# A change to a kernel

A Trainium2 kernel in Tile for eight cores. Each change is traced through the code before it is run; then its result is given, and at the end why.

## The reference

~~~python
import numpy as np
import jax
import jax.numpy as jnp
def _softmax(x, axis=-1):
    return jax.nn.softmax(x, axis=axis)
def _gelu(x):
    return jax.nn.gelu(x, approximate=True)
def _silu(x):
    return jax.nn.silu(x)
def _sigmoid(x):
    return jax.nn.sigmoid(x)
def _layernorm(x, axis=-1, eps=1e-5):
    m = jnp.mean(x, axis=axis, keepdims=True)
    v = jnp.var(x, axis=axis, keepdims=True)
    return (x - m) / jnp.sqrt(v + eps)
def _scatter_add(tgt, idx, src, axis=0):
    return tgt.at[idx].add(src)
def _segment_sum(src, seg, n):
    return jax.ops.segment_sum(src, seg, n)
kernel_name = 'mk_conv_seq_d2_conv_nchw128_168794'
def setup_float32(seed: int = 0):
    np.random.seed(seed)
    _w = jnp.asarray
    def _rec_inputs():
        import jax
        import jax.numpy as jnp
        _gk = jax.random.key(0)
        x = -0.0005207 + 1.001 * jax.random.normal(jax.random.fold_in(_gk, 1), (4, 128, 64, 64), jnp.float32)
        return x
    x = _rec_inputs()
    def _L0_conv_setup():
        import jax, jax.numpy as jnp
        import numpy as np
        key = jax.random.key(0)
        ks = jax.random.split(key, 9)
        B, C, IC, H, W = (4, 128, 64, 64, 64)
        s = 0.05
        return {'x': jax.random.normal(ks[0], (B, C, H, W), dtype=jnp.float32), 'g_w': jax.random.normal(ks[1], (IC, C), dtype=jnp.float32) * s, 'g_b': jax.random.normal(ks[2], (IC,), dtype=jnp.float32) * s, 'theta_w': jax.random.normal(ks[3], (IC, C), dtype=jnp.float32) * s, 'theta_b': jax.random.normal(ks[4], (IC,), dtype=jnp.float32) * s, 'phi_w': jax.random.normal(ks[5], (IC, C), dtype=jnp.float32) * s, 'phi_b': jax.random.normal(ks[6], (IC,), dtype=jnp.float32) * s, 'W_w': jax.random.normal(ks[7], (C, IC), dtype=jnp.float32) * s, 'W_b': jax.random.normal(ks[8], (C,), dtype=jnp.float32) * s}
    _L0_conv_all = _L0_conv_setup()
    _L0_conv_in = {k: v for k, v in _L0_conv_all.items() if k in ('g_w', 'g_b', 'theta_w', 'theta_b', 'phi_w', 'phi_b', 'W_w', 'W_b', )}
    del _L0_conv_all
    def _L1_conv_setup():
        import jax, jax.numpy as jnp
        import numpy as np
        B, C, H, W = (8, 128, 64, 64)
        key = jax.random.key(0)
        ks = jax.random.split(key, 7)
        s = 1.0 / np.sqrt(C)
        return {'x': jax.random.normal(ks[0], (B, C, H, W), dtype=jnp.float32), 'Wq': jax.random.normal(ks[1], (C, C), dtype=jnp.float32) * s, 'bq': jax.random.normal(ks[2], (C,), dtype=jnp.float32) * 0.01, 'Wk': jax.random.normal(ks[3], (C, C), dtype=jnp.float32) * s, 'bk': jax.random.normal(ks[4], (C,), dtype=jnp.float32) * 0.01, 'Wv': jax.random.normal(ks[5], (C, C), dtype=jnp.float32) * s, 'bv': jax.random.normal(ks[6], (C,), dtype=jnp.float32) * 0.01}
    _L1_conv_all = _L1_conv_setup()
    _L1_conv_in = {k: v for k, v in _L1_conv_all.items() if k in ('Wq', 'bq', 'Wk', 'bk', 'Wv', 'bv', )}
    del _L1_conv_all
    return {
        "x": x,
        "L0_conv_g_w": _L0_conv_in["g_w"],
        "L0_conv_g_b": _L0_conv_in["g_b"],
        "L0_conv_theta_w": _L0_conv_in["theta_w"],
        "L0_conv_theta_b": _L0_conv_in["theta_b"],
        "L0_conv_phi_w": _L0_conv_in["phi_w"],
        "L0_conv_phi_b": _L0_conv_in["phi_b"],
        "L0_conv_W_w": _L0_conv_in["W_w"],
        "L0_conv_W_b": _L0_conv_in["W_b"],
        "L1_conv_Wq": _L1_conv_in["Wq"],
        "L1_conv_bq": _L1_conv_in["bq"],
        "L1_conv_Wk": _L1_conv_in["Wk"],
        "L1_conv_bk": _L1_conv_in["bk"],
        "L1_conv_Wv": _L1_conv_in["Wv"],
        "L1_conv_bv": _L1_conv_in["bv"],
    }
def reference_float32(x, L0_conv_g_w, L0_conv_g_b, L0_conv_theta_w, L0_conv_theta_b, L0_conv_phi_w, L0_conv_phi_b, L0_conv_W_w, L0_conv_W_b, L1_conv_Wq, L1_conv_bq, L1_conv_Wk, L1_conv_bk, L1_conv_Wv, L1_conv_bv):
    import jax
    import jax.numpy as jnp
    def _L0_conv_ref(x, g_w, g_b, theta_w, theta_b, phi_w, phi_b, W_w, W_b):
        import jax, jax.numpy as jnp
        import numpy as np
        B, C, H, Wd = x.shape
        N = H * Wd
        xf = x.reshape(B, C, N)
        g_x = jnp.einsum('ic,bcn->bni', g_w, xf) + g_b
        theta_x = jnp.einsum('ic,bcn->bni', theta_w, xf) + theta_b
        phi_x = jnp.einsum('ic,bcn->bin', phi_w, xf) + phi_b[None, :, None]
        f = jnp.einsum('bni,bim->bnm', theta_x, phi_x)
        f_div_C = jax.nn.softmax(f, axis=-1)
        y = jnp.einsum('bnm,bmi->bni', f_div_C, g_x)
        y = y.transpose(0, 2, 1)
        W_y = jnp.einsum('ci,bin->bcn', W_w, y) + W_b[None, :, None]
        return (W_y + xf).reshape(B, C, H, Wd)
    def _L1_conv_ref(x, Wq, bq, Wk, bk, Wv, bv):
        import jax, jax.numpy as jnp
        import numpy as np
        B, C, H, W = (8, 128, 64, 64)
        b, c, h, w = x.shape
        n = h * w
        scale = 1.0 / jnp.sqrt(jnp.asarray(c, x.dtype))
        xf = x.reshape(b, c, n)
        q = jnp.einsum('oc,bcn->bno', Wq, xf) + bq
        k = jnp.einsum('oc,bcn->bcn', Wk, xf) + bk[None, :, None]
        v = jnp.einsum('oc,bcn->bno', Wv, xf) + bv
        attn = jax.nn.softmax(jnp.einsum('bnc,bcm->bnm', q, k) * scale, axis=-1)
        out = jnp.einsum('bnm,bmc->bnc', attn, v)
        return x + out.transpose(0, 2, 1).reshape(b, c, h, w)
    def _gn(v, G=32, eps=1e-5):
        B_, C_, H_, W_ = v.shape
        g = v.reshape(B_, G, C_ // G, H_, W_)
        m = jnp.mean(g, axis=(2, 3, 4), keepdims=True)
        s = jnp.var(g, axis=(2, 3, 4), keepdims=True)
        return ((g - m) / jnp.sqrt(s + eps)).reshape(v.shape)
    def _ln_c(v, eps=1e-6):
        m = jnp.mean(v, axis=1, keepdims=True)
        s = jnp.var(v, axis=1, keepdims=True)
        return (v - m) / jnp.sqrt(s + eps)
    def _ln_t(v, eps=1e-5):
        m = jnp.mean(v, axis=-1, keepdims=True)
        s = jnp.var(v, axis=-1, keepdims=True)
        return (v - m) / jnp.sqrt(s + eps)
    def _to_tokens(v):
        B_, C_, H_, W_ = v.shape
        return v.reshape(B_, C_, H_ * W_).transpose(0, 2, 1)
    def _from_tokens(t, like):
        B_, C_, H_, W_ = like.shape
        return t.transpose(0, 2, 1).reshape(B_, C_, H_, W_)
    x = _L0_conv_ref(x, L0_conv_g_w, L0_conv_g_b, L0_conv_theta_w, L0_conv_theta_b, L0_conv_phi_w, L0_conv_phi_b, L0_conv_W_w, L0_conv_W_b)
    x = _L1_conv_ref(x, L1_conv_Wq, L1_conv_bq, L1_conv_Wk, L1_conv_bk, L1_conv_Wv, L1_conv_bv)
    return x
_drawn_inputs = setup_float32
def setup_float32(seed=0):
    import zlib
    import numpy as np
    out = dict(_drawn_inputs(seed))
    spreads = {}
    factors = {'L0_conv_theta_b': 5.541,
     'L0_conv_phi_b': 64.0,
     'L1_conv_bq': 64.0,
     'L1_conv_bk': 64.0,
     'L1_conv_bv': 5.367}
    for name, (base, spread) in spreads.items():
        noise = np.random.default_rng([zlib.crc32(name.encode()), seed]).standard_normal(out[name].shape)
        drawn = base * np.exp(spread * noise) if base else spread * noise
        out[name] = jnp.asarray(drawn.astype(out[name].dtype))
    for name, factor in factors.items():
        out[name] = (out[name] * factor).astype(out[name].dtype)
    return out
def setup_inputs():
    return {k: jnp.asarray(v).astype(jnp.bfloat16) for k, v in setup_float32(0).items()}
def reference(**inputs):
    out = reference_float32(**{k: v.astype(jnp.float32) for k, v in inputs.items()})
    return jax.tree.map(lambda v: v.astype(jnp.bfloat16), out)
~~~

## The kernel

This version passes the check below.

~~~python
import concourse.bass as bass
import concourse.tile as tile
from concourse import mybir
from concourse.libnrt import (
    TRN2_NUM_CORES_PER_NODE,
    PhysicalAddress,
    get_dma_mask_from_physical,
    logical_to_physical_core_id,
)
import numpy as np
import ml_dtypes
BF = mybir.dt.bfloat16
F32 = mybir.dt.float32
ALU = mybir.AluOpType
ACTF = mybir.ActivationFunctionType
ET = mybir.EngineType
NODE = TRN2_NUM_CORES_PER_NODE
def input_shard_spec():
    return {}
def _same_map():
    a = [logical_to_physical_core_id(l, 0, trn_type="TRN2") for l in range(NODE)]
    b = [logical_to_physical_core_id(l, 1, trn_type="TRN2") for l in range(NODE)]
    return a == b
def _peer(arm, rank):
    lg = arm.logical - arm.logical % 8 + rank
    ph = logical_to_physical_core_id(lg, arm.node_id_4 & 1, trn_type="TRN2")
    pa = PhysicalAddress.from_phys(ph)
    return pa.rid, pa.pnc, get_dma_mask_from_physical(arm.pa.phys, ph)
def kernel(tc: tile.TileContext, ins: dict, outs: list) -> None:
    nc = tc.nc
    from contextlib import ExitStack
    with ExitStack() as st:
        _body(tc, nc, ins, outs[0], st)
def _body(tc, nc, ins, out, st):
    cst = st.enter_context(tc.sbuf_pool(name="cst", bufs=1))
    ppool = st.enter_context(tc.sbuf_pool(name="pp", bufs=6))
    wk = st.enter_context(tc.sbuf_pool(name="wk", bufs=2))
    ps_pool = st.enter_context(tc.psum_pool(name="ps", bufs=3))
    acc_pool = st.enter_context(tc.psum_pool(name="acc", bufs=1))
    def T(shape, dt, name):
        return cst.tile(shape, dt, name=name)
    idt = nc.inline_tensor(np.eye(128, dtype=ml_dtypes.bfloat16), name="idt")
    ident = T([128, 128], BF, "ident")
    wnat = T([128, 3, 128], BF, "wnat")
    wn0 = T([64, 3, 128], BF, "wn0")
    wwn = T([128, 128], BF, "wwn")
    warm = T([128, 512], BF, "warm")
    nc.vector.memset(warm[:], 1.0)
    nc.scalar.dma_start(out=ident[:], in_=idt[:, :])
    nc.sync.dma_start(out=wn0[:, 0, :], in_=ins["L0_conv_theta_w"][:, :])
    nc.scalar.dma_start(out=wn0[:, 1, :], in_=ins["L0_conv_phi_w"][:, :])
    pid = nc.sync.partition_id()
    xv = ins["x"].rearrange("b c (h y) w -> c b h (y w)", h=2)
    b_, h_ = pid // 2, pid % 2
    o_ = 1 - h_
    xo0 = T([128, 512], BF, "xo0")
    xoR = T([128, 3, 512], BF, "xoR")
    xtA = T([128, 4, 512], BF, "xtA")
    def ldx(dst, hh, a, n):
        nc.sync.dma_start(out=dst.rearrange("p (a b t) -> p a b t", a=1, b=1),
                          in_=xv[:, bass.ds(b_, 1), bass.ds(hh, 1), a:a + n])
    ldx(xo0[:], h_, 0, 512)
    ldx(xoR[:].rearrange("p a t -> p (a t)"), h_, 512, 1536)
    ldx(xtA[:].rearrange("p a t -> p (a t)"), o_, 0, 2048)
    xo = [xo0[:]] + [xoR[:, j, :] for j in range(3)]
    xs = xo + [xtA[:, j, :] for j in range(4)]
    thb = T([128, 1], BF, "thb")
    gb = T([128, 2], BF, "gb")
    wb = T([128, 1], BF, "wb")
    bq = T([128, 1], BF, "bq")
    bv = T([128, 1], BF, "bv")
    def col(name):
        return ins[name].rearrange("(p o) -> p o", o=1)
    nc.gpsimd.dma_start(out=thb[0:64, :], in_=col("L0_conv_theta_b"))
    nc.gpsimd.dma_start(out=thb[64:128, :], in_=col("L0_conv_theta_b"))
    nc.scalar.dma_start(out=wn0[:, 2, :], in_=ins["L0_conv_g_w"][:, :])
    g = [T([128, 4, 66], BF, f"g{j}") for j in range(8)]
    v = [T([128, 4, 130], BF, f"v{j}") for j in range(8)]
    for j in range(8):
        nc.gpsimd.memset(g[j][:, :, 64:66], 1.0)
    nc.gpsimd.memset(gb[:], 0.0)
    for j in range(8):
        nc.gpsimd.memset(v[j][:, :, 128:130], 1.0)
    nc.sync.dma_start(out=wwn[:, 0:64], in_=ins["L0_conv_W_w"][:, :])
    nc.sync.dma_start(out=wwn[:, 64:128], in_=ins["L0_conv_W_w"][:, :])
    nc.sync.dma_start(out=wnat[:, 0, :], in_=ins["L1_conv_Wq"][:, :])
    nc.sync.dma_start(out=wnat[:, 1, :], in_=ins["L1_conv_Wv"][:, :])
    nc.sync.dma_start(out=wnat[:, 2, :], in_=ins["L1_conv_Wk"][:, :])
    nc.sync.dma_start(out=gb[0:64, 0:1], in_=col("L0_conv_g_b"))
    nc.sync.dma_start(out=wb[:], in_=col("L0_conv_W_b"))
    nc.sync.dma_start(out=bq[:], in_=col("L1_conv_bq"))
    nc.sync.dma_start(out=bv[:], in_=col("L1_conv_bv"))
    ones = T([128, 2], BF, "ones")
    nc.vector.memset(ones[:], 1.0)
    NB = 8
    x1o = [T([128, 512], BF, f"x1o{j}") for j in range(4)]
    x1t = [T([128, 512], BF, f"x1t{j}") for j in range(4)]
    rbuf = [T([128, 8, 256], BF, f"rbuf{j}") for j in range(NB)]
    for j in range(NB):
        nc.gpsimd.memset(rbuf[j][:].rearrange("p a t -> p (a t)").bitcast(F32), 0.0)
    coll = st.enter_context(
        tc.collective(
            replica_groups=[list(range(8))],
            shared_outs=[t[:] for t in x1t + rbuf],
            sems=4 + NB,
        )
    )
    arms = NODE if _same_map() else 4 * NODE
    def bits(m):
        return bin(m).count("1")
    def send_x1(j):
        for arm in tc.SwitchCoreId([ET.Pool], n=arms):
            r = arm.logical % 8
            rid, pnc, mask = _peer(arm, r ^ 1)
            coll.remote_dma_fused([
                bass.RemoteDMATransfer(
                    dma_engine_mask=mask, srcs=[x1o[j][:]],
                    dsts=[bass.Dst(x1t[j][:], rid=rid, pnc=pnc, write_sem=coll.sems[j].sem)],
                )
            ])
            coll.wait_inc(coll.sems[j], bits(mask), acquire=[x1t[j][:]])
    def send_out(j):
        for arm in tc.SwitchCoreId([ET.Pool], n=arms):
            r = arm.logical % 8
            if r:
                rid, pnc, mask = _peer(arm, 0)
                coll.remote_dma_fused([
                    bass.RemoteDMATransfer(
                        dma_engine_mask=mask, srcs=[rbuf[j][:, 0, :]],
                        dsts=[bass.Dst(rbuf[j][:, r, :], rid=rid, pnc=pnc, write_sem=coll.sems[4 + j].sem)],
                    )
                ])
            else:
                me = arm.pa.phys
                lg0 = arm.logical
                tot = 0
                for o in range(1, 8):
                    po = logical_to_physical_core_id(lg0 + o, arm.node_id_4 & 1, trn_type="TRN2")
                    tot += bits(get_dma_mask_from_physical(po, me))
                coll.wait_inc(coll.sems[4 + j], tot, acquire=[rbuf[j][:]])
    def PS(name):
        return ps_pool.tile([128, 1024], F32, name="ps", tag="ps")
    def AB(k):
        return acc_pool.tile([128, 512], F32, name=f"acc{k}", tag=f"acc{k}")
    wT = T([128, 3, 128], BF, "wT")
    wT1 = T([128, 2, 128], BF, "wT1")
    wwT = T([128, 2, 128], BF, "wwT")
    wbt = T([128, 1], F32, "wbt")
    ksc = T([128, 1], F32, "ksc")
    bqf = T([128, 1], F32, "bqf")
    def warmup(n):
        p = AB(0)
        for k in range(n):
            nc.tensor.matmul(p[:], warm[:, 0:128], warm[:], start=True, stop=True)
    def prep0():
        warmup(9)
        pw = [ps_pool.tile([128, 16, 128], BF, name="pw", tag="ps") for _ in range(2)]
        for k in range(2):
            for d in range(2):
                nc.tensor.transpose(pw[k][:, 0, d * 64:d * 64 + 64], wn0[:, k, :], ident[0:64, 0:64])
        nc.vector.tensor_copy(wT[:, 0, :], pw[0][:, 0, :])
        nc.scalar.copy(wT[:, 1, :], pw[1][:, 0, :])
        warmup(2)
    def prep_g():
        pg = ps_pool.tile([128, 16, 128], BF, name="pg", tag="ps")
        nc.tensor.transpose(pg[:, 0, 0:64], wn0[:, 2, :], ident[0:64, 0:64])
        nc.vector.tensor_copy(wT[:, 2, 0:64], pg[:, 0, 0:64])
    def prep1():
        pw2 = ps_pool.tile([128, 16, 128], BF, name="pw2", tag="ps")
        for k in range(2):
            nc.tensor.transpose(pw2[:, k, :], wnat[:, k, :], ident[:])
        nc.tensor.transpose(pw2[:, 2, :], wwn[:], ident[:])
        nc.vector.memset(wwT[:], 0.0)
        nc.vector.tensor_copy(wT1[:], pw2[:, 0:2, :])
        nc.vector.tensor_copy(wwT[0:64, 0, :], pw2[0:64, 2, :])
        nc.vector.tensor_copy(wwT[64:128, 1, :], pw2[64:128, 2, :])
    def prep2():
        pw3 = PS("pw3")
        nc.tensor.matmul(pw3[:, 0:2], wwT[:, 0, :], gb[:], start=True, stop=False, skip_group_check=True)
        nc.tensor.matmul(pw3[:, 4:6], wnat[:, 2, :], ones[:], start=False, stop=True, skip_group_check=True)
        nc.vector.tensor_scalar(wbt[:], pw3[:, 0:1], wb[:], None, op0=ALU.add)
        nc.vector.tensor_scalar(ksc[:], pw3[:, 4:5], float(128.0 ** -0.5), None, op0=ALU.mult)
        nc.vector.tensor_copy(bqf[:], bq[:])
    th = [T([128, 512], BF, f"th{j}") for j in range(4)]
    ph = [T([128, 512], BF, f"ph{j}") for j in range(8)]
    q1 = [T([128, 512], BF, f"q1{j}") for j in range(4)]
    x1s = x1o + x1t
    def first():
        p = PS("p")
        nc.tensor.matmul(p[:, 0:512], wT[:, 0, :], xo[0], start=True, stop=True)
        nc.vector.tensor_scalar(th[0][:], p[:, 0:512], thb[:], None, op0=ALU.add)
        p = PS("p")
        nc.tensor.matmul(p[:, 0:512], wT[:, 1, :], xo[0], start=True, stop=True)
        nc.scalar.copy(ph[0][:], p[:, 0:512])
    def proj_theta(j):
        p = PS("p")
        nc.tensor.matmul(p[:, 0:512], wT[:, 0, :], xo[j], start=True, stop=True)
        nc.vector.tensor_scalar(th[j][:], p[:, 0:512], thb[:], None, op0=ALU.add)
    def proj_kv(j, phi=True):
        p = PS("p")
        if phi:
            nc.tensor.matmul(p[:, 0:512], wT[:, 1, :], xs[j], start=True, stop=True)
        for k in range(4):
            nc.tensor.matmul(p[:, 512 + 64 * k:576 + 64 * k], xs[j][:, k * 128:(k + 1) * 128],
                             wT[:, 2, 0:64], start=(k == 0), stop=(k == 3), skip_group_check=True)
        if phi:
            nc.vector.tensor_copy(ph[j][:], p[:, 0:512])
        nc.vector.tensor_copy(g[j][:, :, 0:64], p[:, 512:768].rearrange("p (k i) -> p k i", k=4))
    G = []
    seg_first, seg_last, seg_kind, bank = set(), set(), {}, {}
    l0n = [0] * 4
    def A(n, qb):
        for _ in range(n):
            G.append(("0", qb, l0n[qb]))
            l0n[qb] += 1
    nseg = {}
    seg_no = [0]
    def B(qq, *chs, start=True, end=True):
        for k, ch in enumerate(chs):
            i = len(G)
            G.append(("1", qq, ch))
            if k == 0 and start:
                seg_first.add(i)
                seg_no[0] += 1
            bank[i] = seg_no[0] % 2 if qq >= 6 or 3 in chs else 1
            if k == len(chs) - 1 and end:
                seg_last.add(i)
                seg_kind[i] = nseg.get(qq, 0)
                nseg[qq] = nseg.get(qq, 0) + 1
    for _ in range(4):
        A(2, 0); A(2, 1)
    A(8, 0); A(8, 1)
    A(2, 2); B(0, 0, 4); A(2, 2); B(1, 0, 4); A(2, 2); B(2, 0, 4, end=False); A(2, 2); B(2, 1, 5, start=False)
    A(2, 2); B(3, 0, 4, end=False); A(2, 2); B(3, 1, 5, start=False); A(4, 2)
    A(2, 3); B(0, 1, 5); A(2, 3); B(1, 1, 5); A(4, 3)
    B(4, 0, 4, end=False); A(2, 3); B(4, 1, 5, 2, 6, start=False); A(2, 3); B(0, 2, 6); A(2, 3)
    B(5, 0, 4, 1, 5, end=False); A(2, 3); B(5, 2, 6, start=False)
    B(1, 2, 6); B(2, 2, 6); B(3, 2, 6); B(6, 0, 4, 1, 5, 2, 6, 3, 7)
    for qq in range(6):
        B(qq, 3, 7)
    B(7, 0, 4, 1, 5, 2, 6, 3, 7)
    NG = len(G)
    assert NG == 128 and l0n == [16] * 4
    cover = {}
    for k in G:
        assert k not in cover
        cover[k] = 1
    e0 = [G.index(("0", qb, 15)) for qb in range(4)]
    pst, pt, acc = {}, {}, {}
    part = {}
    done = set()
    def S(i):
        L, qb, c = G[i]
        p = PS("p")
        pst[i] = p
        if L == "0":
            ch, half = divmod(c, 2)
            for t in range(2):
                k = half * 2 + t
                lo = 64 * t
                nc.tensor.matmul(p[:, t * 512:(t + 1) * 512], ph[ch][lo:lo + 64, k * 128:(k + 1) * 128],
                                 th[qb][lo:lo + 64, :], start=True, stop=True)
        else:
            assert ("q", qb // 2) in done, (i, G[i])
            qs = q1[qb // 2][:, (qb % 2) * 256:(qb % 2) * 256 + 256]
            for k in range(4):
                nc.tensor.matmul(p[:, k * 256:(k + 1) * 256], x1s[c][:, k * 128:(k + 1) * 128], qs,
                                 start=(k % 2 == 0), stop=(k % 2 == 1), skip_group_check=True)
    def EXP(i):
        pt[i] = ppool.tile([128, 1024], BF, name="pt", tag="pt")
        nc.scalar.activation(pt[i][:], pst.pop(i)[:], ACTF.Exp)
    def PV(i):
        L, qb, c = G[i]
        p = pt.pop(i)
        if L == "0":
            if c == 0:
                acc["0", qb] = AB(1 if qb == 1 else 0)
            a = acc["0", qb]
            ch, half = divmod(c, 2)
            for t in range(2):
                k = half * 2 + t
                for s in range(4):
                    nc.tensor.matmul(a[:, s * 128:s * 128 + 65], p[:, t * 512 + s * 128:t * 512 + (s + 1) * 128],
                                     g[ch][:, k, 0:65], start=(c == 0 and t == 0 and s == 0),
                                     stop=(c == 15 and t == 1), skip_group_check=True)
        else:
            assert ("v", c) in done, (i, G[i])
            f, l = i in seg_first, i in seg_last
            if f:
                acc["1", qb] = AB(bank[i])
            a = acc["1", qb]
            for k in range(4):
                for s in range(2):
                    nc.tensor.matmul(a[:, s * 256:s * 256 + 129], p[:, k * 256 + s * 128:k * 256 + (s + 1) * 128],
                                     v[c][:, k, 0:129], start=(f and k == 0 and s == 0),
                                     stop=(l and k == 3), skip_group_check=True)
            if l:
                seg_end(qb, seg_kind[i], nseg[qb])
    rstat = T([128, 32], F32, "rstat")
    ysb, yT = {}, {}
    def l0_norm(qb):
        a = acc["0", qb][:].rearrange("p (s e) -> p s e", s=4)
        rc = rstat[:, 4 * qb:4 * qb + 4].unsqueeze(2)
        nc.vector.reciprocal(rc, a[:, :, 64:65])
        y = wk.tile([128, 4, 64], BF, name="y", tag="y")
        nc.vector.tensor_tensor(y[:], a[:, :, 0:64], rc.to_broadcast([128, 4, 64]), op=ALU.mult)
        ysb[qb] = y
    def l0_tr(qb):
        p = ps_pool.tile([128, 16, 128], BF, name="ptr", tag="ps")
        y = ysb.pop(qb)
        for s in range(2):
            nc.tensor.transpose(p[:, s, :], y[:, 2 * s:2 * s + 2, :].rearrange("p a i -> p (a i)"), ident[:])
        t = wk.tile([128, 2, 128], BF, name="yT", tag="yT")
        nc.vector.tensor_copy(t[:], p[:, 0:2, :])
        yT[qb] = t
    def l0_w(qb):
        p = PS("p")
        t = yT.pop(qb)
        for s in range(4):
            nc.tensor.matmul(p[:, s * 128:(s + 1) * 128], wwT[:, s % 2, :], t[:, s // 2, :],
                             start=(s == 0), stop=(s == 3), skip_group_check=True)
        nc.vector.scalar_tensor_tensor(x1o[qb][:], p[:, 0:512], wbt[:], xo[qb], op0=ALU.add, op1=ALU.add)
        send_x1(qb)
    def l1_q(qb):
        p = PS("p")
        nc.tensor.matmul(p[:, 0:512], wT1[:, 0, :], x1o[qb][:], start=True, stop=True)
        nc.vector.tensor_scalar(q1[qb][:], p[:, 0:512], bqf[:], ksc[:], op0=ALU.add, op1=ALU.mult)
        done.add(("q", qb))
    def l1_v(ch):
        p = PS("p")
        for k in range(4):
            nc.tensor.matmul(p[:, 128 * k:128 * k + 128], x1s[ch][:, k * 128:(k + 1) * 128],
                             wT1[:, 1, :], start=(k == 0), stop=(k == 3), skip_group_check=True)
        nc.vector.tensor_copy(v[ch][:, :, 0:128], p[:, 0:512].rearrange("p (k i) -> p k i", k=4))
        done.add(("v", ch))
    osb = {}
    order = []
    def seg_end(qq, k, n):
        a = acc["1", qq][:].rearrange("p (s e) -> p s e", s=2)[:, :, 0:129]
        if k < n - 1:
            if k == 0:
                part[qq] = T([128, 2, 129], F32, f"part{qq}")
                nc.vector.tensor_copy(part[qq][:], a)
            else:
                nc.vector.tensor_tensor(part[qq][:], a, part[qq][:], op=ALU.add)
            return
        o = wk.tile([128, 2, 128], BF, name="o", tag="o")
        if k:
            t = part[qq][:]
            nc.vector.tensor_tensor(t, a, t, op=ALU.add)
            a = t
        rc = rstat[:, 16 + 2 * qq:18 + 2 * qq].unsqueeze(2)
        nc.vector.reciprocal(rc, a[:, :, 128:129])
        nc.vector.tensor_tensor(o[:], a[:, :, 0:128], rc.to_broadcast([128, 2, 128]), op=ALU.mult)
        osb[qq] = o
        order.append(qq)
    ov = out.rearrange("b c (h q y) w -> q c b h (y w)", h=2, q=NB)
    def l1_out(qq, last=False):
        p = ps_pool.tile([128, 16, 128], BF, name="ptr", tag="ps")
        o = osb.pop(qq)
        for s in range(2):
            nc.tensor.transpose(p[:, s, :], o[:, s, :], ident[:])
        nc.vector.scalar_tensor_tensor(rbuf[qq][:, 0, :], p[:, 0:2, :].rearrange("p s q -> p (s q)"), bv[:],
                                       x1o[qq // 2][:, (qq % 2) * 256:(qq % 2) * 256 + 256],
                                       op0=ALU.add, op1=ALU.add)
        send_out(qq)
        rv = rbuf[qq][:].rearrange("p (b h) t -> p h b t", b=4)
        for h in range(2):
            eng = nc.scalar if last and h else nc.sync
            eng.dma_start(out=ov[qq][:, :, h, :], in_=rv[:, h])
    tasks = {}
    def at(step, fn, *a):
        tasks.setdefault(step, []).append((fn, a))
    for c, step in ((1, -1), (2, 3), (3, 7), (4, 9), (5, 11), (6, 13), (7, 15)):
        at(step, proj_kv, c)
    at(17, prep1)
    at(19, prep2)
    at(21, proj_theta, 2)
    at(23, proj_theta, 3)
    for qb in range(4):
        e = e0[qb] + 1
        at(e, l0_norm, qb)
        at(e + 1, l0_tr, qb)
        at(e + 3, l0_w, qb)
        at(e + 5, l1_q, qb)
        at(e + 7, l1_v, qb)
        at(e + 9, l1_v, 4 + qb)
    LA = 2
    with tc.manual_schedule(engines={ET.PE, ET.Activation, ET.DVE}):
        prep0()
        first()
        ns = 0
        pend, pend2 = [], []
        for i in range(-LA, NG):
            while ns < NG and (ns <= i + LA or (ns <= i + LA + 1 and ns and G[ns][0] == "0" and G[ns][2] % 2)):
                S(ns)
                EXP(ns)
                ns += 1
            if i == -LA:
                prep_g()
                proj_theta(1)
            if i == -LA + 1:
                proj_kv(0, False)
            for fn, a in tasks.pop(i, []):
                fn(*a)
            if i >= 0:
                PV(i)
                for qq in pend2:
                    l1_out(qq)
                pend2, pend = pend, list(order)
                order.clear()
        for qq in pend2:
            l1_out(qq)
        for s in sorted(tasks):
            for fn, a in tasks[s]:
                fn(*a)
        for qq in pend:
            l1_out(qq, True)
~~~

## The check

Each version is built for the chip and then run in the instruction-level simulator with its race detector on. The run must end, and the outputs must be finite and agree with the reference within bounds. A version can fail by a data race, a semaphore race, a deadlock, NaN or inf, wrong values, a read of memory that it has not written, or a refusal by the build. The simulator fills memory that was never written with NaN and refuses most reads of bytes that still belong to an earlier tile. Tile gives a tile its slot at its first write; tiles of one tag take their slots in the order in which the code first writes them, while other ready work may be reordered; a deadlock over slots is found when the kernel is built.

## Change 1, to the kernel above

~~~diff
--- before.py
+++ after.py
@@ -46,9 +46,9 @@
     wwn = T([128, 128], BF, "wwn")
     warm = T([128, 512], BF, "warm")
     nc.vector.memset(warm[:], 1.0)
+    nc.gpsimd.dma_start(out=wn0[:, 0, :], in_=ins["L0_conv_theta_w"][:, :])
+    nc.gpsimd.dma_start(out=wn0[:, 1, :], in_=ins["L0_conv_phi_w"][:, :])
     nc.scalar.dma_start(out=ident[:], in_=idt[:, :])
-    nc.sync.dma_start(out=wn0[:, 0, :], in_=ins["L0_conv_theta_w"][:, :])
-    nc.scalar.dma_start(out=wn0[:, 1, :], in_=ins["L0_conv_phi_w"][:, :])
     pid = nc.sync.partition_id()
     xv = ins["x"].rearrange("b c (h y) w -> c b h (y w)", h=2)
     b_, h_ = pid // 2, pid % 2
@@ -95,13 +95,16 @@
     NB = 8
     x1o = [T([128, 512], BF, f"x1o{j}") for j in range(4)]
     x1t = [T([128, 512], BF, f"x1t{j}") for j in range(4)]
-    rbuf = [T([128, 8, 256], BF, f"rbuf{j}") for j in range(NB)]
+    W8 = [256] * (NB - 1) + [262]
+    rbuf = [T([128, 8, W8[j]], BF, f"rbuf{j}") for j in range(NB)]
+    stat = rbuf[NB - 1][:].rearrange("p a t -> p (a t)").bitcast(F32).rearrange("p (a t) -> p a t", a=8)[:, :, 128:131]
     for j in range(NB):
         nc.gpsimd.memset(rbuf[j][:].rearrange("p a t -> p (a t)").bitcast(F32), 0.0)
+    nc.gpsimd.memset(stat, 1.0)
     coll = st.enter_context(
         tc.collective(
             replica_groups=[list(range(8))],
-            shared_outs=[t[:] for t in x1t + rbuf],
+            shared_outs=[t[:] for t in x1t + rbuf + v[4:]],
             sems=4 + NB,
         )
     )
@@ -116,9 +119,15 @@
                 bass.RemoteDMATransfer(
                     dma_engine_mask=mask, srcs=[x1o[j][:]],
                     dsts=[bass.Dst(x1t[j][:], rid=rid, pnc=pnc, write_sem=coll.sems[j].sem)],
-                )
+                ),
             ])
-            coll.wait_inc(coll.sems[j], bits(mask), acquire=[x1t[j][:]])
+            coll.remote_dma_fused([
+                bass.RemoteDMATransfer(
+                    dma_engine_mask=mask, srcs=[v[j][:]],
+                    dsts=[bass.Dst(v[4 + j][:], rid=rid, pnc=pnc, write_sem=coll.sems[j].sem)],
+                ),
+            ])
+            coll.wait_inc(coll.sems[j], 2 * bits(mask), acquire=[x1t[j][:], v[4 + j][:]])
     def send_out(j):
         for arm in tc.SwitchCoreId([ET.Pool], n=arms):
             r = arm.logical % 8
@@ -148,12 +157,15 @@
     wbt = T([128, 1], F32, "wbt")
     ksc = T([128, 1], F32, "ksc")
     bqf = T([128, 1], F32, "bqf")
+    thf = T([128, 1], F32, "thf")
+    bvf = T([128, 1], F32, "bvf")
     def warmup(n):
         p = AB(0)
         for k in range(n):
             nc.tensor.matmul(p[:], warm[:, 0:128], warm[:], start=True, stop=True)
     def prep0():
-        warmup(9)
+        warmup(6)
+        nc.vector.tensor_copy(thf[:], thb[:])
         pw = [ps_pool.tile([128, 16, 128], BF, name="pw", tag="ps") for _ in range(2)]
         for k in range(2):
             for d in range(2):
@@ -181,17 +193,23 @@
         nc.vector.tensor_scalar(wbt[:], pw3[:, 0:1], wb[:], None, op0=ALU.add)
         nc.vector.tensor_scalar(ksc[:], pw3[:, 4:5], float(128.0 ** -0.5), None, op0=ALU.mult)
         nc.vector.tensor_copy(bqf[:], bq[:])
+        nc.vector.tensor_copy(bvf[:], bv[:])
     th = [T([128, 512], BF, f"th{j}") for j in range(4)]
     ph = [T([128, 512], BF, f"ph{j}") for j in range(8)]
     q1 = [T([128, 512], BF, f"q1{j}") for j in range(4)]
     x1s = x1o + x1t
     def first():
-        p = PS("p")
-        nc.tensor.matmul(p[:, 0:512], wT[:, 0, :], xo[0], start=True, stop=True)
-        nc.vector.tensor_scalar(th[0][:], p[:, 0:512], thb[:], None, op0=ALU.add)
-        p = PS("p")
-        nc.tensor.matmul(p[:, 0:512], wT[:, 1, :], xo[0], start=True, stop=True)
-        nc.scalar.copy(ph[0][:], p[:, 0:512])
+        for h in range(2):
+            p = PS("p")
+            c = slice(h * 256, h * 256 + 256)
+            nc.tensor.matmul(p[:, 0:256], wT[:, 0, :], xo[0][:, c], start=True, stop=True)
+            nc.tensor.matmul(p[:, 512:768], wT[:, 1, :], xo[0][:, c], start=True, stop=True)
+            if h == 0:
+                nc.vector.tensor_scalar(th[0][:, c], p[:, 0:256], thb[:], None, op0=ALU.add)
+                nc.vector.tensor_copy(ph[0][:, c], p[:, 512:768])
+            else:
+                nc.scalar.activation(th[0][:, c], p[:, 0:256], ACTF.Identity, bias=thf[:])
+                nc.scalar.copy(ph[0][:, c], p[:, 512:768])
     def proj_theta(j):
         p = PS("p")
         nc.tensor.matmul(p[:, 0:512], wT[:, 0, :], xo[j], start=True, stop=True)
@@ -215,6 +233,7 @@
             l0n[qb] += 1
     nseg = {}
     seg_no = [0]
+    fin = [False]
     def B(qq, *chs, start=True, end=True):
         for k, ch in enumerate(chs):
             i = len(G)
@@ -222,7 +241,7 @@
             if k == 0 and start:
                 seg_first.add(i)
                 seg_no[0] += 1
-            bank[i] = seg_no[0] % 2 if qq >= 6 or 3 in chs else 1
+            bank[i] = seg_no[0] % 2 if fin[0] else 1
             if k == len(chs) - 1 and end:
                 seg_last.add(i)
                 seg_kind[i] = nseg.get(qq, 0)
@@ -235,6 +254,8 @@
     A(2, 3); B(0, 1, 5); A(2, 3); B(1, 1, 5); A(4, 3)
     B(4, 0, 4, end=False); A(2, 3); B(4, 1, 5, 2, 6, start=False); A(2, 3); B(0, 2, 6); A(2, 3)
     B(5, 0, 4, 1, 5, end=False); A(2, 3); B(5, 2, 6, start=False)
+    fin[0] = True
+    seg_no[0] = 1
     B(1, 2, 6); B(2, 2, 6); B(3, 2, 6); B(6, 0, 4, 1, 5, 2, 6, 3, 7)
     for qq in range(6):
         B(qq, 3, 7)
@@ -320,7 +341,6 @@
             nc.tensor.matmul(p[:, s * 128:(s + 1) * 128], wwT[:, s % 2, :], t[:, s // 2, :],
                              start=(s == 0), stop=(s == 3), skip_group_check=True)
         nc.vector.scalar_tensor_tensor(x1o[qb][:], p[:, 0:512], wbt[:], xo[qb], op0=ALU.add, op1=ALU.add)
-        send_x1(qb)
     def l1_q(qb):
         p = PS("p")
         nc.tensor.matmul(p[:, 0:512], wT1[:, 0, :], x1o[qb][:], start=True, stop=True)
@@ -332,7 +352,9 @@
             nc.tensor.matmul(p[:, 128 * k:128 * k + 128], x1s[ch][:, k * 128:(k + 1) * 128],
                              wT1[:, 1, :], start=(k == 0), stop=(k == 3), skip_group_check=True)
         nc.vector.tensor_copy(v[ch][:, :, 0:128], p[:, 0:512].rearrange("p (k i) -> p k i", k=4))
+        send_x1(ch)
         done.add(("v", ch))
+        done.add(("v", ch + 4))
     osb = {}
     order = []
     def seg_end(qq, k, n):
@@ -345,6 +367,14 @@
                 nc.vector.tensor_tensor(part[qq][:], a, part[qq][:], op=ALU.add)
             return
         o = wk.tile([128, 2, 128], BF, name="o", tag="o")
+        if qq == 7:
+            rc = wk.tile([128, 2], F32, name="rc", tag="rc")
+            nc.vector.reciprocal(rc[:].unsqueeze(2), a[:, :, 128:129])
+            nc.vector.tensor_scalar(o[:, 0, :], a[:, 0, 0:128], rc[:, 0:1], None, op0=ALU.mult)
+            nc.scalar.activation(o[:, 1, :], a[:, 1, 0:128], ACTF.Identity, scale=rc[:, 1:2])
+            nc.vector.tensor_copy(stat[:, 0, 1:3].unsqueeze(2), a[:, :, 128:129])
+            osb[qq] = o
+            return
         if k:
             t = part[qq][:]
             nc.vector.tensor_tensor(t, a, t, op=ALU.add)
@@ -355,19 +385,38 @@
         osb[qq] = o
         order.append(qq)
     ov = out.rearrange("b c (h q y) w -> q c b h (y w)", h=2, q=NB)
-    def l1_out(qq, last=False):
-        p = ps_pool.tile([128, 16, 128], BF, name="ptr", tag="ps")
-        o = osb.pop(qq)
+    def early_stat():
+        c1 = wk.tile([128, 30], F32, name="c1", tag="c1")
+        nc.vector.tensor_scalar(c1[:], rstat[:, 0:30], 1e-25, None, op0=ALU.is_ge)
+        c2 = wk.tile([128, 30], F32, name="c2", tag="c2")
+        nc.vector.scalar_tensor_tensor(c2[:], rstat[:, 0:30], 1e25, c1[:], op0=ALU.is_le, op1=ALU.mult)
+        nc.vector.tensor_reduce(stat[:, 0, 0:1], c2[:], mybir.AxisListType.X, op=ALU.min)
+    lastp = []
+    def pre_last():
         for s in range(2):
-            nc.tensor.transpose(p[:, s, :], o[:, s, :], ident[:])
-        nc.vector.scalar_tensor_tensor(rbuf[qq][:, 0, :], p[:, 0:2, :].rearrange("p s q -> p (s q)"), bv[:],
-                                       x1o[qq // 2][:, (qq % 2) * 256:(qq % 2) * 256 + 256],
-                                       op0=ALU.add, op1=ALU.add)
+            p = PS("p")
+            nc.tensor.matmul(p[:, 0:128], ident[:], x1o[3][:, 256 + s * 128:384 + s * 128], start=True, stop=False)
+            lastp.append(p)
+    def l1_out(qq):
+        if qq == 7:
+            o = osb.pop(qq)
+            for s in range(2):
+                nc.tensor.matmul(lastp[s][:, 0:128], o[:, s, :], ident[:], start=False, stop=True)
+            nc.scalar.activation(rbuf[qq][:, 0, 0:128], lastp[0][:, 0:128], ACTF.Identity, bias=bvf[:])
+            nc.vector.tensor_scalar(rbuf[qq][:, 0, 128:256], lastp[1][:, 0:128], bvf[:], None, op0=ALU.add)
+        else:
+            p = ps_pool.tile([128, 16, 128], BF, name="ptr", tag="ps")
+            o = osb.pop(qq)
+            for s in range(2):
+                nc.tensor.transpose(p[:, s, :], o[:, s, :], ident[:])
+            nc.vector.scalar_tensor_tensor(rbuf[qq][:, 0, :], p[:, 0:2, :].rearrange("p s q -> p (s q)"), bv[:],
+                                           x1o[qq // 2][:, (qq % 2) * 256:(qq % 2) * 256 + 256],
+                                           op0=ALU.add, op1=ALU.add)
         send_out(qq)
         rv = rbuf[qq][:].rearrange("p (b h) t -> p h b t", b=4)
         for h in range(2):
-            eng = nc.scalar if last and h else nc.sync
-            eng.dma_start(out=ov[qq][:, :, h, :], in_=rv[:, h])
+            eng = nc.scalar if qq == 7 and h else nc.sync
+            eng.dma_start(out=ov[qq][:, :, h, :], in_=rv[:, h, :, 0:256])
     tasks = {}
     def at(step, fn, *a):
         tasks.setdefault(step, []).append((fn, a))
@@ -381,10 +430,9 @@
         e = e0[qb] + 1
         at(e, l0_norm, qb)
         at(e + 1, l0_tr, qb)
-        at(e + 3, l0_w, qb)
+        at(e + 2, l0_w, qb)
+        at(e + 4, l1_v, qb)
         at(e + 5, l1_q, qb)
-        at(e + 7, l1_v, qb)
-        at(e + 9, l1_v, 4 + qb)
     LA = 2
     with tc.manual_schedule(engines={ET.PE, ET.Activation, ET.DVE}):
         prep0()
@@ -403,16 +451,17 @@
                 proj_kv(0, False)
             for fn, a in tasks.pop(i, []):
                 fn(*a)
+            if i == NG - 1:
+                for qq in pend2 + pend:
+                    l1_out(qq)
+                pend2, pend = [], []
+                early_stat()
+                pre_last()
             if i >= 0:
                 PV(i)
                 for qq in pend2:
                     l1_out(qq)
                 pend2, pend = pend, list(order)
                 order.clear()
-        for qq in pend2:
-            l1_out(qq)
-        for s in sorted(tasks):
-            for fn, a in tasks[s]:
-                fn(*a)
-        for qq in pend:
-            l1_out(qq, True)
+        l1_out(7)
+        assert not tasks and not order
~~~

### Trace

1. Hunks, in order.
   - wn0[:,0] and wn0[:,1] loads move to the gpsimd queue.
   - rbuf7 widens to 262 columns. `stat` is an F32 view of its tail, memset to 1.0. v[4:] joins shared_outs.
   - `send_x1` gains a second transfer v[j] to peer v[4+j], and its wait becomes `2 * bits(mask)`.
   - New thf and bvf; warmup 9 to 6; prep2 copies bvf.
   - `first` works in two halves, two PSUM banks per tile.
   - Accumulator banks alternate only once `fin[0]` is set; seg_no is reset to 1.
   - `send_x1` moves from l0_w to l1_v, and l1_v(4+j) is gone.
   - qq 7 gets its own seg_end, pre_last and l1_out branch; early_stat is added.
   - Task steps and the tail loop change.

2. Do wn0 loads still precede use? They fill `wn0[:, 0, :]` and `wn0[:, 1, :]`, plain bf16 copies. Tile orders the transposes in prep0 behind them. `thf` copies thb, whose two halves are loaded by `nc.gpsimd.dma_start`. No PE or DVE result is needed by those loads, so no cycle arises.

3. rbuf7 arithmetic. 8 × 262 bf16 = 2096 elements = 1048 F32 = 8 × 131. `[:, :, 128:131]` is bf16 256..261 of each row. The zero memset covers all 1048 words and then 1.0 goes on the tails, both before the collective opens. The data columns 0..255 do not overlap stat. The output uses `rv[:, h, :, 0:256]`, shape [128,4,256], matching `ov` with y·w = 4·64. Nothing printed reads the remote stat words, so they cannot alter the output.

4. Does the peer hold the right v? The peer is `r ^ 1`, the same batch with the other half, since `b_, h_ = pid // 2, pid % 2`. The peer's v[j] is built from its x1o[j], which lands here as x1t[j] = x1s[4+j]. So received v[4+j] equals what local l1_v(4+j) computed. The whole tile [128,4,130] is sent, including columns 128:130 memset to 1.0, so the denominator column survives.

5. Can the wait pass early? Per sem j the peer adds bits(mask) for x1 and again for v. The wait asks for the sum and acquires both tiles, so no subset of increments satisfies it. The Trainium skill's DMA page warns that intermediate counts of a semaphore shared by two transfers say nothing about which bytes landed; only the full total is used here. Each sem j is used once. Both sends come before the wait, so two peers cannot block each other.

6. Local memset of v[4+j] against the remote write: the memset is issued before `tc.collective`, and v[4:] is declared in shared_outs. The entry handshake itself is not printed. No later local writer of v[4..7] exists, because tasks call l1_v only for 0..3.

7. Schedule by hand. G: e0[0]=23, e0[1]=31, e0[2]=59, e0[3]=91.
   - qb 0: l0_norm 24, tr 25, w 26, l1_v 28, l1_q 29. First B(0,0,4) is at 34,35; S(34) is issued at i=32, after q0. PV(35) needs v4, marked done at 28.
   - qb 1: v 36, q 37. B(2,0,4) is 42,43, issued from 40; B(2,1,5) is 46,47.
   - qb 2: v 64, q 65. B(4,0,4) is 72,73; chunks 2 and 6 come at 78,79.
   - qb 3: v 96, q 97. B(6) is 100..107, with S(100) at i=98; chunk 3 is at 106.
   
   Both asserts hold, and the last task is at 97, so `assert not tasks` holds.

8. Accumulator banks. L0 qb 3 uses bank 0 through 91; l0_norm(3) is emitted at 92. B(5,2,6) finishes in bank 1 at 92,93. With seg_no reset to 1, B(1,2,6) becomes 2, bank 0, first written at 94, after the norm. Then B2 bank 1, B3 0, B6 1, B0..B5 alternate 0,1,0,1,0,1, and B7 gets bank 0. Earlier interleaved L1 segments stay in bank 1 while L0 qb 2 and 3 hold bank 0. Does B(2,…,start=False) keep its accumulator? Yes: `acc` is only reassigned under `if f`.

9. `first`: theta goes in columns 0:256 and phi in 512:768, separate 2 KiB banks, each start=True. For h=0 DVE reads both; for h=1 ACT reads both. Two tiles cover all 512 columns of th0 and ph0. thf is F32 and fully written. The third `ps` slot and a freed pw slot serve them; pw was evacuated earlier in code order.

10. qq 7 in seg_end: nseg is 1, so k=0, n=1, and skipping part is right. DVE and ACT both read acc0, in one bank. The Trainium skill's PSUM page says even two reads collide there; Tile serialises same-bank access by two engines within a tensor. rc is F32 [128,2]; the column scale is legal for ACT. The stat copy writes words 1:3 in F32.

11. pre_last takes two `ps` tiles at i=127. All S calls are over (S(127) went out at i=125), and their EXPs free the slots without depending on later code. Nothing later allocates `ps`. `ident` as stationary gives x1o[3][:, 256+128s…], then `o[:, s, :]` against ident adds the transpose of o, start=False, in the same bank and columns. Does PV(127) between them clear the bits? It runs without a segment start and in the acc bank, so no. The sum plus bvf is the old formula, with one fewer rounding.

12. early_stat reads rstat 0:30: L0 fills 0..15, qq 0..6 fill 16..29; qq 5 ended at 119. Column 30 on is not read. c1, c2 and the min reduce are F32. `pend2 + pend` is empty at 127, since qq 5 was emitted by 121; `order` is empty because each step ends with `order.clear()`.

13. The wk `o` tag has two slots: seg_end(7) at 127 finds qq 4 and 5 transposed already. Space grows by only a few hundred bytes per partition.

14. No fault remains. The riskiest new access is the remote write into v[4+j] read by PV; `coll.wait_inc(coll.sems[j], 2 * bits(mask), acquire=[x1t[j][:], v[4 + j][:]])` closes it. Residual doubt lies in builder rules for the 524-byte remote rows and the entry handshake. The forecast is a pass.

Verdict before the run: it passes the check (chance of passing: 82 in 100).

### Result

The version produced NaN or inf.

~~~text
concourse.bass_interp.WorkerFailure: Worker process crashed during simulation: 3 (exit code 1), 4 (exit code 1), 8 (exit code 1)
Worker 3 raised bass_rust.NonfiniteError: rbuf7_193 has 3 nan elements, 0.0089456106870229%
(The other workers' errors are in this exception's `raised`, and on stderr.)
~~~

## Trying a fix

Worker 3's message names rbuf7_193: 3 NaN elements, 0.0089456106870229%. That share gives 3 of 33536 = 128 × 262 elements, exactly one row `rbuf[j][:, 0, :]` with j = 7, which `send_out` reads as bf16. The `stat` copy puts 256 F32 denominators into that row. Read as bf16, each word's low half is arbitrary mantissa bits; exponent bits all ones there make a NaN or inf, about one word in 256. The 1.0 fill and the 0 or 1 flag have zero low halves. The change's `nc.vector.tensor_copy(stat[:, 0, 1:3]...)` is the fault. The row must hold finite bf16 elements: rounding each denominator into columns 259 and 261, the high halves, keeps valid F32 words over the fill's zero low halves and needs no altered transfer. The cut message shows no numbers for workers 4 and 8; likely the same.

~~~diff
--- before.py
+++ after.py
@@ -373,5 +373,6 @@
             nc.vector.tensor_scalar(o[:, 0, :], a[:, 0, 0:128], rc[:, 0:1], None, op0=ALU.mult)
             nc.scalar.activation(o[:, 1, :], a[:, 1, 0:128], ACTF.Identity, scale=rc[:, 1:2])
-            nc.vector.tensor_copy(stat[:, 0, 1:3].unsqueeze(2), a[:, :, 128:129])
+            hi = rbuf[qq][:, 0, 258:262].rearrange("p (s e) -> p s e", e=2)[:, :, 1:2]
+            nc.vector.tensor_copy(hi, a[:, :, 128:129])
             osb[qq] = o
             return
~~~

Both sides of the copy are [128, 2, 1]; words 1 and 2 of `stat` become bf16-rounded denominators with zero low halves, so every one of the 262 sent columns is finite. The loss is precision in statistics from which the output takes nothing. Semaphore counts and space are unchanged. The remaining risk is a second fault hidden by the early stop, in the final remote send or its 524-byte rows; the data path itself traced clean. Chance of passing: 86 in 100.

The patched version passed the check.

The pass confirms that bf16-rounded denominators remove the non-finite elements; it was not run on a chip. It only quiets the check: the words of `stat` are still sent as bf16, the output takes nothing from them before or after the patch, and the price is that each denominator there is rounded to bf16. "exactly one row `rbuf[j][:, 0, :]`" reads too much into the share: an equally shaped destination row fits as well. The word-0 flag is still stored as F32 and relies on being 0 or 1.

## Why change 1 failed

The finite check goes by the dtype of the access, not of the store: the send names the bytes through the bf16 tile. Before the change, `rbuf` held only bf16 results, or zeros from the F32 memset, and a zero has finite halves.

On a chip only the checker objects: the transfer copies bytes, and the output takes only `rv[:, h, :, 0:256]`.

The trace in hindsight. Step 3 stopped short. It counted the words of `stat` correctly, then closed with "Nothing printed reads the remote stat words, so they cannot alter the output". That asks only about the output, while the check also fails on a NaN met on the way, and the local reader `srcs=[rbuf[j][:, 0, :]]` is printed. Step 10 met the store, "The stat copy writes words 1:3 in F32", and did not ask which dtype the next reader uses. Step 14's "No fault remains" is false: it raised the 524-byte rows as a builder matter and not as a matter of their contents.

Step 5 gives a false reason: "Both sends come before the wait, so two peers cannot block each other". `coll.wait_inc` by default holds no engine; it delays this core's later accesses to the acquired buffers, and the end of the kernel. The conclusion about the combined count stands. Step 11 is also wrong to end with "one fewer rounding": `o` is rounded to bf16 in both versions, a transpose adds no rounding, and both versions make two additions and one rounding to bf16. The schedule, bank and column numbers in steps 7, 8 and 12 recount correctly.

To carry over. When a change stores F32 values through a bitcast view of a bf16 tile, find every later access that names those bytes as bf16, sends included, and ask whether the low half of each F32 word can be a NaN or inf pattern there, even if the output never uses it.
